# A change to a kernel

A Trainium2 kernel in raw Bass. Each change is traced through the code before it is run; then its result is given, and at the end why.

## The inputs

From the reference program:

~~~python
kernel_name = 'mk_gnn_resnorm_d2_gnn_r8_a1c2d4'
~~~

The reference program's inputs, by name, type and shape:

~~~text
x: float32 [6250, 128]
src: int32 [106250]
dst: int32 [106250]
edge_attr_128: float32 [106250, 128]
L0_gnn_W: float32 [256, 384]
L0_gnn_b: float32 [256]
L0_gnn_gamma: float32 [256]
L0_gnn_beta: float32 [256]
L1_gnn_W1: float32 [128, 64]
L1_gnn_b1: float32 [64]
L1_gnn_W2: float32 [64, 128]
L1_gnn_b2: float32 [128]
L1_gnn_gamma: float32 [128]
L1_gnn_beta: float32 [128]
~~~

## The kernel

This version passes the check below. Parts that the changes do not touch are left out, as marked.

~~~python
from contextlib import ExitStack
import concourse.bass as bass
from concourse import mybir
ALU = mybir.AluOpType
ACT = mybir.ActivationFunctionType
AX_X = mybir.AxisListType.X
F32 = mybir.dt.float32
BF16 = mybir.dt.bfloat16
I32 = mybir.dt.int32
I16 = mybir.dt.int16
F16 = mybir.dt.float16
PE_ENGINE = mybir.EngineType.PE
DVE_ENGINE = mybir.EngineType.DVE
SP_ENGINE = mybir.EngineType.SP
P = 128
N_NODES, N_EDGES, H = 6250, 106250, 128
# ... lines 17 to 25 left out
G = 8
SLOTS = -(-((N_EDGES + 2 * -(-BLOCKS // 2) * P) // P) // (2 * G)) * (2 * G)
N_GROUPS = SLOTS // G
# ... lines 29 to 35 left out
EARLY, EARLY_BLOCKS, EARLY_TILES = 34, 16, 300
PAIRS = -(-BLOCKS // 2)
KEYS = 2 * PAIRS
def wait(eng, semaphore, value):
    if not isinstance(value, int) or value > 0:
        eng.wait_ge(semaphore, value)
def settle(eng, turns):
    eng.sem_inc(turns, 1)
def groups(eng, front, back, n, slots, lag=1, head=None):
    def turn(g, s, use):
        if not isinstance(g, int) or g < n:
            front(g, s, use)
        if back is not None and not (isinstance(g, int) and g < lag):
            back(g - lag, (s - lag) % slots, use if s >= lag else use - 1)
    head = head or 2 * slots
    for g in range(head):
        turn(g, g % slots, g // slots + 1)
    with eng.Fori(head // slots, n // slots) as it:
        for s in range(slots):
            turn(slots * it + s, s, it + 1)
    if back is not None:
        for g in range(n, n + lag):
            turn(g, g % slots, g // slots + 1)
def build(nc, x, src, dst, edge, W, bias, gamma0, beta0, W1, b1, W2, b2, gamma1, beta1, out):
    ctx = ExitStack()
    with ctx:
        def sb(name, shape, dt):
            return ctx.enter_context(nc.sbuf_tensor(name, shape, dt))
        def sem(name):
            return ctx.enter_context(nc.semaphore(name))
# ... lines 66 to 70 left out
        early_d = nc.dram_tensor("early_d", (P, EARLY, G * (H + 1)), F32).ap()
# ... lines 72 to 93 left out
        arena = sb("arena", [P, ARENA], F32)
# ... lines 95 to 97 left out
        def tmp(shape, dt):
            n = 1
            for s in shape:
                n *= s
            words = n if dt in (F32, I32) else -(-n // 2)
            v = arena[:, cursor[0]:cursor[0] + words]
            cursor[0] += words
            assert cursor[0] <= ARENA, cursor[0]
            if dt != F32:
                v = v.bitcast(dt)
                if dt in (BF16, I16, F16):
                    v = v[:, 0:n]
            if len(shape) == 2:
                v = v.rearrange("p (a b) -> p a b", a=shape[0])
            elif len(shape) == 3:
                v = v.rearrange("p (a b c) -> p a b c", a=shape[0], b=shape[1])
            return v
        psum = ctx.enter_context(nc.psum_tensor("psum", [P, 8, 512], F32))
        def bank(i):
            return psum[:, i, :]
# ... lines 118 to 121 left out
        IN_SLOTS = 3
# ... lines 123 to 184 left out
        s_wt, s_we, s_xt, s_xe = sem("w_transposed"), sem("w_copied"), sem("x_transposed"), sem("x_copied")
# ... lines 186 to 215 left out
        with nc.Block() as block:
            @block.sync
            def _(sp):
# ... lines 219 to 228 left out
                def load(g, s):
                    sp.dma_start(e_buf[:, s, :, 0:H], edge_in[:, bass.ds(g * G_IN, G_IN), :]).then_inc(s_el[s], 16)
# ... lines 231 to 235 left out
                for b0 in range(0, BLOCKS, 7):
# ... lines 237 to 239 left out
                    for k in range(7):
                        sp.dma_start(rec_d[:, bass.ds(last[k], 1), :], zeros.unsqueeze(1)).then_inc(s_lz, 16)
# ... lines 242 to 257 left out
            def _(pool):
# ... lines 259 to 278 left out
                for ramp, first in ((iota256[:], 1), (iota1b[:], 1), (iota1h[:], 1), (iota_t[:, :, 0:TILE_RUN], 0)):
                    nc.gpsimd.iota(ramp, [[1, ramp.shape[1]]] if len(ramp.shape) == 2 else [[ramp.shape[2], ramp.shape[1]], [1, ramp.shape[2]]],
                                   base=first, channel_multiplier=0, allow_small_or_imprecise_dtypes=True).then_inc(s_const, 1)
# ... lines 282 to 285 left out
                def scatter(it1, s):
# ... lines 287 to 289 left out
                    for k in range(G_IN):
                        nc.gpsimd.indirect_dma_start(rec_rows, bass.IndirectOffsetOnAxis(e_idx[:, s, k:k + 1], 0),
# ... lines 292 to 302 left out
                nc.gpsimd.indirect_dma_start(rec_rows, bass.IndirectOffsetOnAxis(row_i[0:TAIL, T_IN:T_ALL], 0),
# ... lines 304 to 308 left out
            def _(act):
                act.wait_ge(s_wt, 1)
                nc.scalar.activation(wabT, bank(4), ACT.Copy).then_inc(s_we, 1)
                nc.scalar.activation(weT[:], bank(5)[:, 0:Z], ACT.Copy).then_inc(s_we, 1)
                def xt(b):
# ... lines 314 to 316 left out
                    nc.scalar.activation(xT[:, b % 2, :], x_bank(b), ACT.Copy).then_inc(s_xe, 1)
                def tables(b):
# ... lines 319 to 321 left out
                    nc.scalar.activation(b_f[:, b % 2, :], bank(4 + b % 2)[:, Z:2 * Z], ACT.Copy).then_inc(s_bc, 1)
                    nc.scalar.activation(aparts[:, b, 0, :], bank(4 + b % 2)[:, 0:Z], ACT.Copy).then_inc(s_p[0], 1)
                    act.wait_ge(s_m[0], b + 1)
                    nc.scalar.activation(aparts[:, b, 1, :], bank(4 + b % 2)[:, 0:Z], ACT.Copy).then_inc(s_p[1], 1)
# ... lines 326 to 328 left out
                    nc.scalar.activation(aparts[:, b, 2, :], bank(4 + b % 2)[:, 0:Z], ACT.Copy).then_inc(s_p[2], 1)
                    act.wait_ge(s_bc, b + 1)
                    act.dma_start(b_tab[b * P:(b + 1) * P, :], b_f[:, b % 2, :]).then_inc(s_bst[b % 2], 16)
                def fill(g, s, used):
# ... lines 333 to 335 left out
                    cols = bass.ds(g * G_IN, G_IN)
                    nc.scalar.activation(e_buf[:, s, :, H:H + 1].bitcast(I32).rearrange("p g a -> p (g a)"), dst_i[:, cols], ACT.Copy).then_inc(s_er[s], 1)
                    nc.scalar.activation(e_buf[:, s, :, H + 1:H + 2].rearrange("p g a -> p (g a)"), loc1[:, cols], ACT.Copy).then_inc(s_er[s], 1)
                    nc.scalar.activation(e_idx[:, s, :], row_i[:, cols], ACT.Copy).then_inc(s_er[s], 1)
# ... lines 340 to 349 left out
                first = g // IN_SLOTS
                act.wait_ge(s_dl0, 32)
                nc.scalar.activation(t_buf[:, H:H + 1].bitcast(I32), dst_i[:, T_IN:T_ALL], ACT.Copy).then_inc(s_tr, 1)
                nc.scalar.activation(t_buf[:, H + 1:H + 2], loc1[:, T_IN:T_ALL], ACT.Copy).then_inc(s_tr, 1)
                def distance(t, k):
                    if not isinstance(t, int) or t >= HOTS:
                        act.wait_ge(s_lane, t + (1 - HOTS))
                    nc.scalar.activation(off_lane[:, k % HOTS, :], iota1h[:], ACT.Square, bias=lane_f[:, bass.ds(t, 1)]).then_inc(s_off, 1)
                def lanes(b):
                    act.wait_ge(s_card, 5 * b + 5)
                    distance(b * G_IN, 0)
                    for k in range(G_IN):
# ... lines 362 to 364 left out
                        if not isinstance(b, int) or t >= HOTS:
                            act.wait_ge(s_list, t + (1 - HOTS))
                        act.wait_ge(s_off, t + 1)
                        for i, v in enumerate((v_a, v_b)):
                            last = nc.scalar.activation(hot_lane[:, k % HOTS, i, :], off_lane[:, k % HOTS, :], ACT.Relu, bias=v[:, bass.ds(t, 1)], scale=-2048.0)
                        last.then_inc(s_lane, 1)
                with act.Fori(first, FILLED) as it:
# ... lines 372 to 393 left out
            def _(dve):
# ... lines 395 to 399 left out
                def hot(dest, hi, b):
                    n = dest.shape[1]
                    return nc.vector.tensor_tensor(by_col(dest), hi[:, bass.ds(b * G_IN, G_IN)].unsqueeze(1).broadcast_to([P, n // G_IN, G_IN]),
# ... lines 403 to 427 left out
                def early_enough():
                    after(nc.vector.tensor_scalar(early_key, tend[:, PAIRS - 1:PAIRS], float(G * EARLY), None, ALU.is_ge))
# ... lines 430 to 503 left out
                def hots(t, s, used):
                    if used is not None:
                        dve.wait_ge(s_list, used)
                    nc.vector.tensor_scalar(hot_tile[:, s, :].rearrange("p (a b) -> p a b", b=TILE_RUN), iota_t[:, :, 0:TILE_RUN],
                                            tile_f[:, bass.ds(t, 1)], None, ALU.is_equal).then_inc(s_hot, 1)
                def places(b):
                    cols = bass.ds(b * G_IN, G_IN)
# ... lines 511 to 550 left out
                after(nc.vector.tensor_scalar(l1_idx[:, 0:G * EARLY], l1_idx[:, 0:G * EARLY], early_key, None, ALU.add))
            @block.tensor
            def _(pe):
# ... lines 554 to 560 left out
                def transpose(b):
                    if b >= 2:
                        pe.wait_ge(s_xe, b - 1)
                    nc.tensor.transpose(x_bank(b), x_sb[:, b, :], ident[:]).then_inc(s_xt, 1)
                def product(b):
                    if b + 1 < BLOCKS:
                        transpose(b + 1)
                    pe.wait_ge(s_xe, b + 1)
# ... lines 569 to 603 left out
                def running(upto, first):
                    sums = RUNNING[:, 0:upto.shape[1] // G_IN]
                    return nc.tensor.matmul(sums, onesb, by_col(upto)[:, :, G_IN - 1], start=first, stop=True, skip_group_check=True)
# ... lines 607 to 624 left out
                def rank_dst(b, first):
# ... lines 626 to 630 left out
                    running(upto_d, first).then_inc(s_rnd, 1)
# ... lines 632 to 642 left out
                pe.wait_ge(s_xe, BLOCKS)
# ... lines 644 to 652 left out
        YG, YS = 4, 4
        Y_GROUPS = SLOTS // YG
        rec = tmp([YS, YG, REC], F32)
        bg = tmp([YS, YG, Z], F32)
        zb = tmp([YS, YG, Z], F32)
        hot = tmp([YS, YG, P], BF16)
        hotT = tmp([YS, YG, P], BF16)
        eT = tmp([2, YG, P], F32)
        zt = tmp([YS, 2, YG * P], F32)
        sq_junk = tmp([2, YG * P], F32)
        sums = tmp([4, Y_GROUPS], F32)
        totals = tmp([4], F32)
        assert cursor[0] <= APARTS_AT, (cursor[0], APARTS_AT)
        CG, CS = 5, 4
        CHUNKS = Y_GROUPS // CG
        assert Y_GROUPS % CG == 0 and CHUNKS % CS == 0
        ZL_AT = ARENA - CS * CG * Z * YG * P // P
        zl = arena[:, ZL_AT:ARENA].rearrange("p (g h n) -> p g h n", h=2, n=YG * P)
        AHEAD = 3
        s_zl = [sem(f"z_loaded{i}") for i in range(CS)]
        def piece(j):
            at = (j + 1) % CS * CG
            return slice(at, at + CG)
        assert ZL_AT + CG * Z * YG >= APARTS_AT
        s_rl = [sem(f"rec_loaded{i}") for i in range(YS)]
        s_bg = [sem(f"b_gathered{i}") for i in range(YS)]
        s_zs = [sem(f"z_stored{i}") for i in range(YS)]
# ... lines 680 to 684 left out
        with nc.Block() as block:
            @block.sync
            def _(sp):
# ... lines 688 to 690 left out
                def load(g, s, use):
                    wait(sp, s_bg[s], (use - 1) * (16 * YG))
# ... lines 693 to 696 left out
                    sp.dma_start(rec[:, s, :, :], rec_d[:, bass.ds(g * YG, YG), :]).then_inc(s_rl[s], 16)
                groups(sp, load, None, Y_GROUPS, YS)
                sp.wait_ge(s_zp, 2 * Y_GROUPS)
                for s in range(YS):
                    sp.wait_ge(s_zs[s], 16 * len(range(s, AHEAD * CG, YS)))
                for j in range(AHEAD):
                    sp.dma_start(zl[:, piece(j), :, :].rearrange("p g h n -> p g (h n)"), z_d[:, j * CG:(j + 1) * CG, :]).then_inc(s_zl[j], 16)
            @block.gpsimd
            def _(pool):
                def gather(g, s, use):
# ... lines 707 to 709 left out
                    for k in range(YG):
                        nc.gpsimd.indirect_dma_start(bg[:, s, k, :], None, b_tab,
                                                     bass.IndirectOffsetOnAxis(rec[:, s, k, H:H + 1].bitcast(I32), 0)).then_inc(s_bg[s], 16)
                groups(pool, gather, None, Y_GROUPS, YS)
                for s in range(YS):
                    pool.wait_ge(s_bg[s], (Y_GROUPS // YS) * 16 * YG)
            @block.vector
            def _(dve):
                def hots(g, s, use):
                    wait(dve, s_rl[s], use * 16)
                    wait(dve, s_oht, g - 3)
                    for k in range(YG):
                        last = nc.vector.tensor_scalar(hot[:, s, k, :], iota1b[:], rec[:, s, k, H + 1:H + 2], None, ALU.is_equal)
                    last.then_inc(s_oh, 1)
                def add(g, s, use):
                    wait(dve, s_bg[s], use * (16 * YG))
# ... lines 726 to 730 left out
                def behind(g, s, use):
                    wait(dve, s_et, g + 1)
                    wait(dve, s_zp, 2 * g - 2)
                    nc.vector.tensor_copy(eT[:, s % 2, :, :].rearrange("p g n -> p (g n)"), bank(1)).then_inc(s_ee, 1)
                    if not (isinstance(g, int) and g == 0):
                        add(g - 1, (s - 1) % YS, use if s >= 1 else use - 1)
                groups(dve, hots, behind, Y_GROUPS, YS)
                add(Y_GROUPS - 1, (Y_GROUPS - 1) % YS, (Y_GROUPS - 1) // YS + 1)
                n = [0]
                def after(ins):
                    n[0] += 1
                    ins.then_inc(s_fc, 1)
                    dve.wait_ge(s_fc, n[0])
                dve.wait_ge(s_gb, 32)
                dve.wait_ge(s_zc, 2 * Y_GROUPS)
                dve.wait_ge(s_sq, 2 * Y_GROUPS)
                mean, ex2, var = stat[:, 8:10], stat[:, 10:12], stat[:, 12:14]
                after(nc.vector.tensor_reduce(totals, sums, op=ALU.add, axis=AX_X))
                after(nc.vector.tensor_scalar(mean, totals[:, 0:2], 1.0 / N_EDGES, None, ALU.mult))
                after(nc.vector.tensor_scalar(ex2, totals[:, 2:4], 1.0 / N_EDGES, None, ALU.mult))
                after(nc.vector.tensor_tensor(var, mean, mean, ALU.mult))
                after(nc.vector.tensor_tensor(var, ex2, var, ALU.subtract))
                after(nc.vector.tensor_scalar(var, var, 0.0, BN_EPS, ALU.max, ALU.add))
                dve.wait_ge(s_fin, 1)
                after(nc.vector.reciprocal(ex2, var))
                after(nc.vector.tensor_tensor(bn_s, ex2, stat[:, 4:6], ALU.mult))
                after(nc.vector.tensor_tensor(mean, mean, bn_s, ALU.mult))
                after(nc.vector.tensor_tensor(bn_t, stat[:, 6:8], mean, ALU.subtract))
                after(nc.vector.tensor_scalar(stat[:, 4:5], bn_s[:, 1:2], -1.0, None, ALU.mult))
                after(nc.vector.tensor_scalar(stat[:, 5:6], bn_t[:, 1:2], -1.0, None, ALU.mult))
                after(nc.vector.memset(stat[:, 6:7], 2.0 ** -64))
            @block.scalar
            def _(act):
                def copies(g, s, use):
                    wait(act, s_rl[s], use * 16)
                    nc.scalar.activation(srcloc[:, bass.ds(g * YG, YG)], rec[:, s, :, H + 1:H + 2].rearrange("p g a -> p (g a)"), ACT.Copy).then_inc(s_sl, 1)
                    wait(act, s_oht, g + 1)
                    wait(act, s_zp, 2 * g - 6)
                    nc.scalar.activation(hotT[:, s, :, :].rearrange("p g n -> p (g n)"), bank(0).bitcast(BF16)[:, 0:YG * P], ACT.Copy).then_inc(s_ohe, 1)
                def keep(g, s, use):
                    wait(act, s_zs[s], (use - 1) * 16)
                    for h in range(2):
                        wait(act, s_zt, 2 * g + (h + 1))
                        nc.scalar.activation(zt[:, s, h, :], zt_bank(s, h), ACT.Copy, accum_out=sums[:, h, bass.ds(g, 1)]).then_inc(s_zc, 1)
                    for h in range(2):
                        wait(act, s_zc, 2 * g + (h + 1))
                        wait(act, s_sq, 2 * g + (h - 1))
# ... lines 778 to 785 stand in the diff
            def _(pe):
                def transposes(g, s, use):
                    wait(pe, s_oh, g + 1)
                    wait(pe, s_ohe, g)
                    for k in range(YG):
                        last = nc.tensor.transpose(bank(0).bitcast(BF16)[:, k * P:(k + 1) * P], hot[:, s, k, :], identb[:])
                    last.then_inc(s_oht, 1)
                    wait(pe, s_rl[s], use * 16)
                    wait(pe, s_ee, g)
                    for k in range(YG):
                        last = nc.tensor.transpose(bank(1)[:, k * P:(k + 1) * P], rec[:, s, k, 0:H], ident[:])
                    last.then_inc(s_et, 1)
                def product(g, s, use):
                    _, blocks = nc.values_load_multi_w_load_instructions(
                        blk_row[0:1, 0, bass.ds(g * YG, YG)], engines=[PE_ENGINE], min_val=0, max_val=BLOCKS - 1,
                        skip_runtime_bounds_check_because="the ids are clamped when made")
                    wait(pe, s_ohe, g + 1)
                    wait(pe, s_ee, g + 1)
                    for q in range(2):
                        wait(pe, s_za, 2 * g + (q - 1))
                        for a in range(2):
                            k = 2 * q + a
                            zp = bank(3 + q % 2)[:, a * Z:(a + 1) * Z]
                            nc.tensor.matmul(zp, eT[:, s % 2, k, :], weT[:], start=True, stop=False)
                            for part in range(3):
                                rhs = aparts[:, bass.ds(blocks[k], 1), part, :].rearrange("p a z -> p (a z)")
                                last = nc.tensor.matmul(zp, hotT[:, s, k, :], rhs, start=False, stop=(part == 2))
                        last.then_inc(s_zp, 1)
                def turn_over(g, s, use):
                    for h in range(2):
                        wait(pe, s_zc, 2 * g + (h - 3))
                        if h == 0:
                            wait(pe, s_za, 2 * g + 2)
                        for k in range(YG):
                            last = nc.tensor.transpose(zt_bank(s, h)[:, k * P:(k + 1) * P], zb[:, s, k, h * H:(h + 1) * H], ident[:])
                        last.then_inc(s_zt, 1)
                def behind(g, s, use):
                    product(g, s, use)
                    if not (isinstance(g, int) and g == 0):
                        turn_over(g - 1, (s - 1) % YS, use if s >= 1 else use - 1)
                groups(pe, transposes, behind, Y_GROUPS, YS)
                turn_over(Y_GROUPS - 1, (Y_GROUPS - 1) % YS, (Y_GROUPS - 1) // YS + 1)
        fresh()
        agg = tmp([BLOCKS + 3, H], F32)
        x_ring = tmp([2, G, H + 1], F32)
# ... lines 831 to 837 stand in the diff
            sem(n) for n in ("sigmoid", "one_less_sigmoid", "v_scaled", "logs", "softplus", "messageT", "hot32",
                             "message_transposed", "message_copied", "segment_product", "segment_added", "zero_weights"))
        PAUSE = EARLY_TILES // (CG * YG) // CS + 1
        assert EARLY_TILES == (PAUSE * CS - 1) * CG * YG
        def chunks(eng, step, pause=None, after_steps=0):
            for c in range(CS):
                step(c, c, 0)
            with eng.Fori(1, PAUSE) as it:
                for j in range(CS):
                    step(CS * it + j, j, it)
            if pause is not None:
                for j in range(after_steps):
                    step(CS * PAUSE + j, j, PAUSE)
                pause()
                for j in range(after_steps, CS if after_steps else 0):
                    step(CS * PAUSE + j, j, PAUSE)
            with eng.Fori(PAUSE + (1 if after_steps else 0), CHUNKS // CS) as it:
                for j in range(CS):
                    step(CS * it + j, j, it)
        def chunk_half(j, h):
            return zl[:, piece(j), h, :]
        def ring(j, g):
            return (CG * j + g) % 4
        fresh(after_ring)
        x1 = tmp([BLOCKS, H + 1], F32)
        norms = []
        def norm_arrays():
            norms.append([tmp([BLOCKS], F32) for _ in range(6)] + [tmp([BLOCKS, 6], F32), tmp([BLOCKS, 2], F32)])
        norm_arrays()
        xb = tmp([2, G, H + 1], F32)
        gi = tmp([4, G], I32)
        agg1 = tmp([2 * PAIRS, H + 1], F32)
        enh = tmp([BLOCKS, H], F32)
        scr0 = enh
        x1b = tmp([BLOCKS, H], F32)
        hT = tmp([2, 512], F32)
        w1s = tmp([64], F32)
        b1s = tmp([1], F32)
        fresh(BLOCKS * H)
        gb = tmp([2, H], F32)
        w2s = tmp([H], F32)
        assert cursor[0] <= (BLOCKS + 3) * H
        s_xs = sem("x1_stored")
        eps = stat[:, 14:15]
# ... lines 882 to 886 left out
        class Norm:
# ... lines 888 to 897 left out
                for b in BY_DVE[i]:
                    last = nc.vector.bn_aggr(self.two[:, b, :], self.six[:, b, :])
                last.then_inc(self.dve, 1)
            def dve_root(self, i):
                nc.vector.wait_ge(self.act, 5 * i + 5)
                nc.vector.reciprocal(self.root[:, PARTS[i]], self.deviation[:, PARTS[i]]).then_inc(self.inverted, 1)
                nc.vector.wait_ge(self.inverted, 2 * i + 1)
                a = span(BY_ACT[i])
                nc.vector.tensor_tensor(self.less_scaled[:, a], self.less_mean[:, a], self.root[:, a], ALU.mult).then_inc(self.inverted, 1)
            def act_stats(self, i, y, junk):
                a = span(BY_ACT[i])
                for b in BY_ACT[i]:
                    last = nc.scalar.activation(junk[:, b, :], y[:, b, 0:H], ACT.Copy, accum_out=self.total[:, b:b + 1])
                last.then_inc(self.act, 1)
                nc.scalar.wait_ge(self.act, 5 * i + 1)
                nc.scalar.activation(self.less_mean[:, a], self.total[:, a], ACT.Copy, scale=-1.0 / H).then_inc(self.act, 1)
                nc.scalar.wait_ge(self.act, 5 * i + 2)
                for b in BY_ACT[i]:
                    last = nc.scalar.activation(junk[:, b, :], y[:, b, 0:H], ACT.Square, bias=self.less_mean[:, b:b + 1],
                                                accum_out=self.squares[:, b:b + 1])
                last.then_inc(self.act, 1)
            def act_root(self, i):
                d, a = span(BY_DVE[i]), span(BY_ACT[i])
                nc.scalar.wait_ge(self.act, 5 * i + 3)
                nc.scalar.activation(self.deviation[:, a], self.squares[:, a], ACT.Sqrt, bias=eps, scale=1.0 / H).then_inc(self.act, 1)
                nc.scalar.wait_ge(self.dve, 2 * i + 2)
                nc.scalar.activation(self.deviation[:, d], self.two[:, d, 1:2].rearrange("p b a -> p (b a)"), ACT.Sqrt, bias=eps).then_inc(self.act, 1)
            def dve_scale(self, i, y, dest, written):
                for b in BY_DVE[i]:
                    last = nc.vector.tensor_scalar(dest[:, b, 0:H], y[:, b, 0:H], self.two[:, b, 0:1], self.root[:, b:b + 1], ALU.subtract, ALU.mult)
                last.then_inc(written, 1)
            def act_scale(self, i, y, dest, written):
                nc.scalar.wait_ge(self.inverted, 2 * i + 2)
                for b in BY_ACT[i]:
                    last = nc.scalar.activation(dest[:, b, 0:H], y[:, b, 0:H], ACT.Identity, bias=self.less_scaled[:, b:b + 1], scale=self.root[:, b:b + 1])
                last.then_inc(written, 1)
        norm0 = Norm("norm0", norms[0])
        s_x1w, s_x1a, s_t1, s_t1c = sem("x1_by_dve"), sem("x1_by_act"), sem("x1_transposed"), sem("x1T_copied")
        CH = [(b, min(4, BLOCKS - b)) for b in range(0, BLOCKS, 4)]
        x1T = agg
        s_eps = sem("eps_made")
        flat = x_sb[:].rearrange("p b f -> p (b f)")
        x1e = flat[:, 0:EARLY_BLOCKS * (H + 1)].rearrange("p (b f) -> p b f", f=H + 1)
        x_ring2 = flat[:, 0:2 * G * (H + 1)].rearrange("p (s k f) -> p s k f", s=2, k=G)
# ... lines 942 to 954 stand in the diff
        s_xb2 = [sem(f"early_loaded{i}") for i in range(2)]
        s_gi, s_hg, s_sg, s_fg = sem("list_columns"), sem("hot_by_dst"), sem("average_product"), sem("average_added")
        s_m1, s_m1c, s_m2, s_m2c = (sem(n) for n in ("mlp1", "mlp1_relu", "mlp2", "mlp2_copied"))
        s_xb, s_h1 = sem("x1_and_beta"), sem("h_row_of_ones")
        HEAD = 4
        DIRECT = N_GROUPS - EARLY
        ROUNDS = EARLY // 2
        RING = 6
        assert 4 * HEAD >= len(CH) + 2 and EARLY % 2 == 0 and DIRECT >= 4 * ROUNDS and 6 * G % RING == 0
        def first_tile(kind, n):
            return n * G if kind == "early" else n * G + EARLY * G
        def turns(eng, step):
            def round_of(i):
                before = (6 * i - 1, 5, "direct", 4 * i - 1)
                order = (("early", 2 * i, 0, i + 1), ("direct", 4 * i, 0, i + 1), ("direct", 4 * i + 1, 1, i + 1),
                         ("early", 2 * i + 1, 1, i + 1), ("direct", 4 * i + 2, 2, i + 1), ("direct", 4 * i + 3, 3, i + 1))
                for place, (kind, n, s, use) in enumerate(order):
                    step(6 * i + place, place, kind, n, s, use, None if isinstance(i, int) and i == 0 and place == 0 else before)
                    before = (6 * i + place, place, kind, n)
            for i in range(HEAD):
                round_of(i)
            with eng.Fori(HEAD, ROUNDS) as it:
                round_of(it)
            before = (6 * ROUNDS - 1, 5, "direct", 4 * ROUNDS - 1)
            for j, n in enumerate(range(4 * ROUNDS, DIRECT)):
                step(6 * ROUNDS + j, j, "direct", n, n % XS, n // XS + 1, before)
                before = (6 * ROUNDS + j, j, "direct", n)
        with nc.Block() as block:
            @block.sync
            def _(sp):
# ... lines 985 to 990 stand in the diff
                def store_early():
                    sp.wait_ge(s_x1e, 1)
                    sp.dma_start(x1_tab[ROWS:ROWS + EARLY_BLOCKS * P, :].rearrange("(b p) f -> p b f", p=P), x1e).then_inc(s_xs, 16)
                chunks(sp, load, store_early, CS - 1)
                for i, part in enumerate(PARTS):
                    sp.wait_ge(s_x1w, i + 1)
                    sp.wait_ge(s_x1a, i + 1)
                    sp.dma_start(x1_tab[0:ROWS, :].rearrange("(b p) f -> p b f", p=P)[:, part, :], x1[:, part, :]).then_inc(s_xs, 16)
                sp.wait_ge(s_fl, CHUNKS * CG + 2)
                sp.dma_start(w1s, W1).then_inc(s_wl, 16)
                sp.dma_start(w2s[0:64, :], W2).then_inc(s_wl, 16)
                sp.dma_start(w2s[64:65, :], b2.rearrange("(a n) -> a n", a=1)).then_inc(s_wl, 16)
                with nc.allow_non_contiguous_dma(reason="a column, once"):
                    sp.dma_start(b1s[0:64, :], b1.rearrange("(p a) -> p a", a=1)).then_inc(s_wl, 16)
# ... lines 1005 to 1011 stand in the diff
                sp.wait_ge(s_wl, 16 * 6)
            @block.gpsimd
            def _(pool):
                nc.gpsimd.memset(eps, LN_EPS).then_inc(s_eps, 1)
# ... lines 1016 to 1035 stand in the diff
                pool.wait_ge(s_xs, 48)
                settle(pool, s_turn)
                def gather(n, s, use):
                    wait(pool, s_gi, n + 1)
                    if s < 2:
                        wait(pool, s_sg, 24 * (2 * use) + (8 * s - 80))
                    else:
                        wait(pool, s_sg, 24 * (2 * use) + (8 * s - 72))
                    settle(pool, s_turn)
                    rows(s)
                groups(pool, gather, None, 4 * ROUNDS, XS, head=XS)
                for n in range(4 * ROUNDS, DIRECT):
                    pool.wait_ge(s_gi, n + 1)
                    before = n - XS
                    pool.wait_ge(s_sg, 8 * (3 * (before // 2) + 2 + before % 2 if before < 4 * ROUNDS else 2 * ROUNDS + before + 1))
                    rows(n % XS)
            @block.scalar
            def _(act):
                def copies(c, j):
# ... lines 1055 to 1062 stand in the diff
                        wait(act, s_zl[j + i], it * 16 + 16)
                        u, v = chunk_half(j + i, 0), chunk_half(j + i, 1)
                        nc.scalar.activation(u, u, ACT.Sigmoid, bias=bn_t[:, 0:1], scale=bn_s[:, 0:1]).then_inc(s_sig, 1)
                        wait(act, s_spl, c + (i - 1))
                        nc.scalar.activation(ex[:, i, :, :], v, ACT.Sigmoid, bias=stat[:, 5:6], scale=stat[:, 4:5]).then_inc(s_q, 1)
                        if i == 0 and not first:
                            copies(c - 2, (j - 2) % CS)
                    for i in range(2):
                        v = chunk_half(j + i, 1)
                        wait(act, s_q, c + (i + 1))
                        nc.scalar.activation(v, v, ACT.Identity, bias=bn_t[:, 1:2], scale=bn_s[:, 1:2]).then_inc(s_v, 1)
                    for i in range(2):
                        nc.scalar.activation(ex[:, i, :, :], ex[:, i, :, :], ACT.Ln, bias=stat[:, 6:7]).then_inc(s_lg, 1)
                        if i == 0 and not first:
                            copies(c - 1, (j - 1) % CS)
                for c in range(0, CS, 2):
                    pair(c, c, 0)
                with act.Fori(1, CHUNKS // CS) as it:
                    for j in range(0, CS, 2):
                        pair(CS * it + j, j, it)
                for c in (CHUNKS - 2, CHUNKS - 1):
                    copies(c, c % CS)
                act.wait_ge(s_fl, CHUNKS * CG + 2)
                act.wait_ge(s_eps, 1)
                norm0.act_stats(0, agg, scr0)
                norm0.act_root(0)
                norm0.act_stats(1, agg, scr0)
                norm0.act_root(1)
                for i in range(2):
                    norm0.act_scale(i, agg, x1, s_x1a)
                act.wait_ge(s_xs, 16)
                for c, (b0, nb) in enumerate(CH):
                    act.wait_ge(s_t1, c + 1)
                    nc.scalar.activation(x1T[:, b0:b0 + nb, :].rearrange("p b n -> p (b n)"), bank(c % 2)[:, 0:nb * P], ACT.Copy).then_inc(s_t1c, 1)
                def columns(n, s, use):
                    if not (isinstance(n, int) and n < XS):
                        act.wait_ge(s_xe[s], (use - 1) * (16 * G) + EARLY_IN[s])
                    nc.scalar.activation(gi[:, s, :], l1_idx[:, bass.ds(n * G + EARLY * G, G)], ACT.Copy).then_inc(s_gi, 1)
                    if not isinstance(n, int):
                        return
                    if 1 <= n <= len(CH):
                        relu(n - 1)
                    if 2 <= n <= len(CH) + 1:
                        enhanced(n - 2)
                def relu(c):
                    nb = CH[c][1]
                    act.wait_ge(s_m1, c + 1)
                    if c >= 2:
                        act.wait_ge(s_m2, c - 1)
                    nc.scalar.activation(hT[0:64, c % 2, 0:nb * P], bank(6)[0:64, 0:nb * P], ACT.Relu, bias=b1s[0:64, :]).then_inc(s_m1c, 1)
                def enhanced(c):
                    b0, nb = CH[c]
                    act.wait_ge(s_m2, c + 1)
                    nc.scalar.activation(enh[:, b0:b0 + nb, :].rearrange("p b n -> p (b n)"), bank(7)[:, 0:nb * P], ACT.Copy, scale=ALPHA).then_inc(s_m2c, 1)
                groups(act, columns, None, DIRECT, XS, head=4 * HEAD)
            @block.vector
            def _(dve):
                def adds(c):
                    _, firsts = nc.values_load_multi_w_load_instructions(
                        blk_row[0:1, 0, :].rearrange("a (g k) -> a g k", k=YG)[:, bass.ds(c * CG, CG), 0], engines=[DVE_ENGINE], min_val=0, max_val=BLOCKS - 1,
                        skip_runtime_bounds_check_because="the ids are clamped when made")
                    return firsts
                def add(c, j, g, first):
                    n, r = c * CG + g, ring(j, g)
                    wait(dve, s_sc, n + 1)
                    wait(dve, s_fl, n + 2)
                    dest = agg[:, bass.ds(first, YG), :].rearrange("p a f -> p (a f)")
                    nc.vector.tensor_tensor(dest, bank(4 + r), dest, ALU.add).then_inc(s_fl, 1)
                def hots(c, g):
                    wait(dve, s_sc, c * CG + (g - CG + 1))
                    for k in range(YG):
                        t = (c * CG + g) * YG + k
                        last = nc.vector.tensor_scalar(hotf[:, g, k, :], iota1, srcloc[:, bass.ds(t, 1)], None, ALU.is_equal)
                    last.then_inc(s_hf, 1)
                def step(c, j, it):
# ... lines 1138 to 1144 left out
                    before = not (isinstance(c, int) and c == 0)
                    if before:
                        firsts = adds(c - 1)
                    for g in range(CG):
# ... lines 1149 to 1160 left out
                def normalise_early():
                    dve.wait_ge(s_fl, EARLY_TILES // YG + 2)
# ... lines 1163 to 1182 left out
                for g in range(CG):
                    add(CHUNKS - 1, (CHUNKS - 1) % CS, g, firsts[g])
                dve.wait_ge(s_fl, CHUNKS * CG + 2)
# ... lines 1186 to 1192 left out
                def pairs_of(kind, n):
                    _, pairs = nc.values_load_multi_w_load_instructions(
                        blk_row[0:1, 1, bass.ds(first_tile(kind, n), G)], engines=[DVE_ENGINE], min_val=0, max_val=PAIRS - 1,
                        skip_runtime_bounds_check_because="the ids are clamped when made")
                    return pairs
                def pair_add(u, place, k, pair):
                    wait(dve, s_sg, 8 * u + (k + 1))
                    wait(dve, s_fg, 8 * u + (k + 1))
                    dest = agg1.rearrange("p (c h) f -> p c (h f)", h=2)[:, bass.ds(pair, 1), :].rearrange("p a f -> p (a f)")
                    nc.vector.tensor_tensor(dest, bank((8 * place + k) % RING)[:, 0:2 * (H + 1)], dest, ALU.add).then_inc(s_fg, 1)
                def hots_and_adds(u, place, kind, n, s, use, before):
                    if before is not None:
                        pairs = pairs_of(*before[2:])
                    wait(dve, s_sg, 8 * u - 8)
                    for k in range(G):
                        t = first_tile(kind, n) + k
                        last = nc.vector.tensor_scalar(hotg[:, place % 2, k, :], iota256[:], l1_loc[:, bass.ds(t, 1)], None, ALU.is_equal)
                        if before is not None:
                            if k == G - 1:
                                last.then_inc(s_hg, 1)
                            pair_add(*before[0:2], k, pairs[k])
                    if before is None:
                        last.then_inc(s_hg, 1)
                dve.sem_inc(s_fg, 1)
                nc.vector.memset(hT[64:65, :, :], 1.0).then_inc(s_h1, 1)
                dve.wait_ge(s_wl, 16 * 6)
                nc.vector.tensor_tensor(x1b, x1[:, :, 0:H], gb[:, 1, :].unsqueeze(1).broadcast_to([P, BLOCKS, H]), ALU.add).then_inc(s_xb, 1)
                turns(dve, hots_and_adds)
                pairs = pairs_of("direct", DIRECT - 1)
                for k in range(G):
                    pair_add(2 * ROUNDS + DIRECT - 1, DIRECT - 1 - 4 * ROUNDS, k, pairs[k])
            @block.tensor
            def _(pe):
                def back(c, j, g):
                    n, r = c * CG + g, ring(j, g)
                    if g == 0:
                        pe.wait_ge(s_msgT, c + 1)
                    wait(pe, s_mc, n - 3)
                    for k in range(YG):
                        last = nc.tensor.transpose(bank(r)[:, k * P:(k + 1) * P], zl[:, piece(j).start + g, 0, k * P:(k + 1) * P], ident[:])
                    last.then_inc(s_mt, 1)
                def segment(c, j, g):
                    n, r = c * CG + g, ring(j, g)
                    _, window = nc.values_load_multi_w_load_instructions(
                        blk_row[0:1, 2, bass.ds(n * YG, YG)], engines=[PE_ENGINE], min_val=0, max_val=YG - 1,
                        skip_runtime_bounds_check_because="every block has a tile, so four tiles in a row lie in four blocks in a row")
                    wait(pe, s_fl, n - 1)
                    nc.tensor.matmul(bank(4 + r), zerob, identb[:].unsqueeze(1).broadcast_to([P, YG, P]), start=True, stop=False, skip_group_check=True)
                    wait(pe, s_mc, n + 1)
# ... lines 1242 to 1251 stand in the diff
                        if g >= LAG:
                            segment(c, j, g - LAG)
                        elif not (isinstance(c, int) and c == 0):
                            segment(c - 1, (j - 1) % CS, g - LAG + CG)
                pe.wait_ge(s_zw, 1)
                chunks(pe, step)
                for g in range(CG - LAG, CG):
                    segment(CHUNKS - 1, (CHUNKS - 1) % CS, g)
                for c, (b0, nb) in enumerate(CH):
                    pe.wait_ge(s_x1w, 1 if b0 + nb <= PARTS[0].stop else 2)
                    pe.wait_ge(s_x1a, 1 if b0 + nb <= PARTS[0].stop else 2)
                    if c >= 2:
                        pe.wait_ge(s_t1c, c - 1)
                    for k in range(nb):
                        last = nc.tensor.transpose(bank(c % 2)[:, k * P:(k + 1) * P], x1[:, b0 + k, 0:H], ident[:])
                    last.then_inc(s_t1, 1)
                def mlp1(c):
                    b0, nb = CH[c]
                    if c >= 1:
                        pe.wait_ge(s_m1c, c)
                    nc.tensor.matmul(bank(6)[0:64, 0:nb * P], w1s, x1T[:, b0:b0 + nb, :].rearrange("p b n -> p (b n)"),
                                     start=True, stop=True).then_inc(s_m1, 1)
                def mlp2(c):
                    nb = CH[c][1]
                    pe.wait_ge(s_m1c, c + 1)
                    if c >= 1:
                        pe.wait_ge(s_m2c, c)
                    for k in range(nb):
                        last = nc.tensor.matmul(bank(7)[:, k * P:(k + 1) * P], hT[0:65, c % 2, k * P:(k + 1) * P], w2s[0:65, :], start=True, stop=True)
                    last.then_inc(s_m2, 1)
                def product(u, place, kind, n, s, use, before):
                    if kind == "direct" and isinstance(n, int) and n < len(CH):
                        mlp1(n)
                    if kind == "direct" and isinstance(n, int) and 1 <= n <= len(CH):
                        mlp2(n - 1)
                    wait(pe, s_hg, u + 1)
                    if kind == "early":
                        wait(pe, s_xb2[s], use * 16)
                    else:
                        wait(pe, s_xe[s], use * (16 * G) + EARLY_IN[s])
                    rows = xb[:, s, :, :] if kind == "early" else ring_slot(s)
                    for k in range(G):
                        wait(pe, s_fg, 8 * u + (k + 2 - RING))
# ... lines 1295 to 1399 left out
~~~

## The check

Each version is built for the chip and then run in the instruction-level simulator with its race detector on. The run must end, and the outputs must be finite and agree with the reference within bounds. A version can fail by a data race, a semaphore race, a deadlock, NaN or inf, wrong values, a read of memory that it has not written, or a refusal by the build. The simulator fills memory that was never written with NaN and refuses most reads of bytes that still belong to an earlier tile.

## Change 1, to the kernel above

~~~diff
--- before.py
+++ after.py
@@ -778,8 +778,6 @@
                         nc.scalar.activation(sq_junk[:, h, :], zt[:, s, h, :], ACT.Square, accum_out=sums[:, 2 + h, bass.ds(g, 1)]).then_inc(s_sq, 1)
                     act.dma_start(z_d[:, bass.ds(g, 1), :], zt[:, s, :, :].rearrange("p h n -> p (h n)").unsqueeze(1)).then_inc(s_zs[s], 16)
                 groups(act, copies, keep, Y_GROUPS, YS, lag=3)
-                for s in range(YS):
-                    act.wait_ge(s_zs[s], (Y_GROUPS // YS) * 16)
                 act.wait_ge(s_fc, 6)
                 nc.scalar.activation(stat[:, 12:14], stat[:, 12:14], ACT.Sqrt).then_inc(s_fin, 1)
             @block.tensor
@@ -831,7 +829,7 @@
         after_ring = cursor[0]
         ex = tmp([2, CG, YG * P], F32)
         hotf = tmp([CG, YG, P], F32)
-        msg = tmp([4, YG * P], F32)
+        msg = tmp([CG, YG * P], F32)
         zerob = tmp([P], BF16)
         assert cursor[0] <= ZL_AT
         (s_sig, s_q, s_v, s_lg, s_spl, s_msgT, s_hf, s_mt, s_mc, s_sc, s_fl, s_zw) = (
@@ -942,13 +940,15 @@
         XS = 4
         def ring_slot(s):
             return x_ring[:, s, :, :] if s < 2 else x_ring2[:, s - 2, :, :]
+        def ring_half(i):
+            return x_ring if i == 0 else x_ring2
         rest = flat[:, EARLY_BLOCKS * (H + 1):]
         six = rest[:, 0:EARLY_BLOCKS * 6].rearrange("p (b f) -> p b f", f=6)
         two = rest[:, EARLY_BLOCKS * 6:EARLY_BLOCKS * 8].rearrange("p (b f) -> p b f", f=2)
         ve, re, te = (rest[:, EARLY_BLOCKS * i:EARLY_BLOCKS * (i + 1)] for i in (8, 9, 10))
         s_ek, s_x1e = sem("early_chain"), sem("early_x1")
         s_xe = [sem(f"x1_gathered{i}") for i in range(XS)]
-        s_be = [sem(f"early_stored{i}") for i in range(XS)]
+        s_be = [sem(f"early_stored{i}") for i in range(2)]
         EARLY_IN = [len(range(i, EARLY, XS)) * (16 * G) for i in range(XS)]
         s_wl = sem("w12_loaded")
         hotg = flat[:, BLOCKS * H - 4 * G * P:].rearrange("p (s k n) -> p s k n", s=2, k=G)
@@ -985,6 +985,9 @@
                 def load(c, j, it):
                     if isinstance(c, int) and c < AHEAD:
                         return
+                    if isinstance(c, int) and c == AHEAD:
+                        for s in range(YS):
+                            sp.wait_ge(s_zs[s], (Y_GROUPS // YS) * 16)
                     wait(sp, s_mt, CG * c - CG * (CS - 1))
                     settle(sp, s_sp_turn)
                     sp.dma_start(zl[:, piece(j), :, :].rearrange("p g h n -> p g (h n)"), z_d[:, bass.ds(c * CG, CG), :]).then_inc(s_zl[j], 16)
@@ -1005,7 +1008,7 @@
                 for i, v in enumerate((gamma1, beta1)):
                     sp.dma_start(gb[:, i, :], v.rearrange("(a n) -> a n", a=1).broadcast_to([P, H])).then_inc(s_wl, 16)
                 for n in range(EARLY):
-                    sp.wait_ge(s_be[n % XS], (n // XS + 1) * 16)
+                    sp.wait_ge(s_be[n // 2 % 2], (n // 4 + 1) * 16)
                     if n >= 2:
                         sp.wait_ge(s_sg, 24 * n - 40)
                     sp.dma_start(xb[:, n % 2, :, :].rearrange("p k f -> p (k f)"), early_d[:, n, :]).then_inc(s_xb2[n % 2], 16)
@@ -1016,20 +1019,22 @@
                 ready = nc.gpsimd.value_load(need[0:1, 0:1], min_val=16, max_val=48)
                 pool.wait_ge(s_xs, ready)
                 settle(pool, s_turn)
-                def keep(g):
-                    pool.wait_ge(s_xe[g % XS], (g // XS + 1) * (16 * G))
-                    pool.dma_start(early_d[:, g, :], ring_slot(g % XS).rearrange("p k f -> p (k f)")).then_inc(s_be[g % XS], 16)
+                def keep(q):
+                    for g in (2 * q, 2 * q + 1):
+                        pool.wait_ge(s_xe[g % XS], (g // XS + 1) * (16 * G))
+                    pool.dma_start(early_d[:, 2 * q:2 * q + 2, :].rearrange("p g c -> p (g c)"),
+                                   ring_half(q % 2).rearrange("p s k f -> p (s k f)")).then_inc(s_be[q % 2], 16)
                 for g in range(EARLY):
-                    if g >= XS:
-                        pool.wait_ge(s_be[g % XS], g // XS * 16)
+                    if g >= XS and g % 2 == 0:
+                        pool.wait_ge(s_be[g // 2 % 2], g // XS * 16)
                     for k in range(G):
                         nc.gpsimd.indirect_dma_start(ring_slot(g % XS)[:, k, :], None, x1_tab,
                                                      bass.IndirectOffsetOnAxis(l1_idx[:, g * G + k:g * G + k + 1], 0)).then_inc(s_xe[g % XS], 16)
-                    if g >= 1:
-                        keep(g - 1)
-                keep(EARLY - 1)
-                for i in range(XS):
-                    pool.wait_ge(s_be[i], len(range(i, EARLY, XS)) * 16)
+                    if g >= 2 and g % 2 == 0:
+                        keep(g // 2 - 1)
+                keep(EARLY // 2 - 1)
+                for i in range(2):
+                    pool.wait_ge(s_be[i], len(range(i, EARLY // 2, 2)) * 16)
                 def rows(s):
                     for k in range(G):
                         nc.gpsimd.indirect_dma_start(ring_slot(s)[:, k, :], None, x1_tab, bass.IndirectOffsetOnAxis(gi[:, s, k:k + 1], 0)).then_inc(s_xe[s], 16)
@@ -1055,8 +1060,8 @@
                     for g in range(CG):
                         n, r = c * CG + g, ring(j, g)
                         wait(act, s_mt, n + 1)
-                        wait(act, s_sc, n - 3)
-                        nc.scalar.activation(msg[:, r, :], bank(r), ACT.Copy).then_inc(s_mc, 1)
+                        wait(act, s_sc, n - 4)
+                        nc.scalar.activation(msg[:, g, :], bank(r), ACT.Copy).then_inc(s_mc, 1)
                 def pair(c, j, it):
                     first = isinstance(c, int) and c == 0
                     for i in range(2):
@@ -1242,10 +1247,10 @@
                     wait(pe, s_hf, n + 1)
                     slots = bank(4 + r).rearrange("p (w n) -> p w n", n=P)
                     for k in range(YG):
-                        last = nc.tensor.matmul(slots[:, bass.ds(window[k], 1), :].rearrange("p a n -> p (a n)"), hotf[:, g, k, :], msg[:, r, k * P:(k + 1) * P],
+                        last = nc.tensor.matmul(slots[:, bass.ds(window[k], 1), :].rearrange("p a n -> p (a n)"), hotf[:, g, k, :], msg[:, g, k * P:(k + 1) * P],
                                                 start=False, stop=(k == YG - 1), skip_group_check=True)
                     last.then_inc(s_sc, 1)
-                LAG = 3
+                LAG = 4
                 def step(c, j, it):
                     for g in range(CG):
                         back(c, j, g)
~~~

### Trace

1. The diff by hunk.
 - Block two, ACT: the closing waits on `s_zs[0..3]` are removed (stores `zt` -> `z_d`).
 - `msg` grows from 4 to CG=5 slots, 512 more words.
 - `ring_half` is new, and `s_be` shrinks from 4 semaphores to 2.
 - SP `load`: at c == 3 it waits for every `s_zs`.
 - SP early reload: new `s_be` index and value.
 - Pool: `keep(q)` stores two groups at once, with new waits.
 - ACT `copies`: `msg` is indexed by g, wait `s_sc` n-4.
 - PE: `segment` reads `msg[:, g]`, LAG 3 -> 4.

2. Sizes: BLOCKS=49, Z=256, SLOTS=880, Y_GROUPS=220, CHUNKS=44, EARLY=34, N_GROUPS=110.

3. Pool stores. Gather g writes slot g%4, and half q%2 holds groups 2q and 2q+1.
 - keep(0) is issued after gather 2. Gather 4 waits `s_be[0]` >= 16, which is store 0. Gather 5 sits behind that same wait.
 - keep(1) follows gather 4, and gather 6 waits `s_be[1]` >= 16.
 - At g=32 the wait is 128 on `s_be[0]`: q=0,2,...,14 gives eight stores. keep(15) follows gather 32, and keep(16) comes after the loop.
 - Final waits are 9*16 and 8*16, matching 17 stores.
 
 Each `keep` waits on `s_xe` of both groups. The next store on a semaphore is issued only after a wait for the previous one, so increments cannot mix.

4. SP reload. n=0 and n=1 wait `s_be[0]` >= 16. n=2 waits `s_be[1]` >= 16. n=33 gives index 0, value 9*16, which is store 16. Shapes: both sides are 2*8*129 elements, and `x_ring` and `x_ring2` are each contiguous. These close.

5. Does `msg` reuse race? Copy n writes slot n%5, last read by segment n-5. `wait(act, s_sc, n - 4)` means segments 0 to n-5 are complete. For n=5 the wait is 1, segment 0. `segment` waits `s_mc` n+1 before reading. Ordered.

6. PE order with LAG 4: back n, then segment n-4. For c=0, segment 0 follows back 4. For c=1, g=0..3 give segments (0,1)..(0,4), and g=4 gives (1,0). The tail `range(CG - LAG, CG)` runs 1..4 of chunk 43, so every segment runs once.

7. Can this order deadlock? Copy n needs segment n-5, issued right after back n-1. Back n needs copy n-4, which needs back n-4 and segment n-9, both already issued. Segment m needs add m-4 (`s_fl` m-1, with two counts ahead), and that add needs segment m-4. On ACT, copies(14) come in pair 16 after load 16. SP issues loads 16, 17 and 18 before `store_early`, needing backs through chunk 14 at most. No cycle there.

8. DVE `hots(c, 1)` and the add of (c-1, 1) need segment (c-1, 1), which now follows back(c, 0) and so needs `s_msgT` >= c+1. With LAG 3 the first such dependence was g=2. If DVE made chunk c's message only after g=1, that would hang. The lines placing the message are left out, so this stays open; a message made before the loop is harmless.

9. PSUM: transposes still use banks 0..3 behind `s_mc` n-3, and products use banks 4..7 behind `s_fl`. Nothing there moved.

10. The removed wait. Consumers of `z_d`: block two loads groups 0..14 after its own waits. In block three, c=3 now waits for 55*16 on each `s_zs`, before any group from 15 on is read. The DRAM read is covered.

11. The same stores also read `zt` in SBUF. Who protects those bytes? Stores 216..219 use `zt` slots 0..3 and are issued late on ACT. `keep` waits only `(use - 1) * 16`, the previous store in that slot. Their completion was waited on only by the removed lines. `s_fc`, `s_zc` and `s_sq` track compute and not the DMA.

12. Layout in words, offsets from each phase's start, taking REC as about 130 (its line is left out):
 - Block two: rec 2080, bg to 6176, zb to 10272, hot to 11296, hotT to 12320, eT to 13344, `zt` 13344..17440.
 - Block three after `fresh()`: agg to 6656, x_ring to 8720, ex to 13840, `hotf` 13840..16400, `msg` to 18960.
 
 A different REC could shift block two's by some words, but `zt` lies inside the ex/hotf/msg span either way.

13. Is the first `hotf` write ordered after the stores? In `hots(0, g)` the wait is `s_sc` <= 0, so nothing is emitted. Its operands are iota and `srcloc`. Chunks 0..2 are loaded without the new SP wait, which begins only at c=3, on SP. So neither `hotf`, nor the first `ex` and `msg` writes for chunks 0..2, hang on `s_zs`.

14. Does the block boundary close it? The Trainium skill's DMA page says a DMA's completion is known only by its full semaphore count, and that the issuing queue gives no such order. An engine barrier after ACT has issued the stores therefore does not show that `zt` has been read. The ACT sqrt and DVE chain make an overlap in time less likely but order nothing. Whether the boundary drains DMAs is not printed.

15. Space: block three gains 512 words against `assert cursor[0] <= ZL_AT`. ARENA is left out, so the limit `ZL_AT` cannot be formed.

16. Weighing: the pooled stores and the `msg` ring count out correctly. The hang of step 8 and the space of step 15 rest on unseen lines. The strongest finding is the last `zt` stores, still reading SBUF that DVE's `hotf` and ACT's `ex` overwrite in the next block with no wait between. The forecast is a data race there, with a pass possible if the block end orders outstanding DMAs.

Verdict before the run: it fails with a data race (chance of passing: 33 in 100).

### Result

The version failed with a data race.

~~~text
RaceCondition: Single-core race (core 0)
WRITE(arena) without proper synchronization with prior op READ(arena) that updates z_stored0 to 880, but this WRITE only waited on z_stored0 >= 864. The prior op is SDMA packets on HWDGE queue of Activation (qActDynamicHW) engines 0,1,2,3,4,5,6,7,8,9,10,11,12,13,14,15 (#265 on engine 0).
Prior Instruction I-7927 : ACT DMACopy out=[dt.float32@z_d_set:R[Activation_tmp_7925][[225280, 128], [1, 1024]], R64[Activation_bcreg1_lo:Activation_bcreg1_hi]] in=[dt.float32@arena_set+13344:[[39560, 128], [1, 1024]], R64[Activation_bcreg1_lo:Activation_bcreg1_hi]] queue=qActDynamicHW mode=Copy oob_is_err=True cce_op=AluOpType.bypass single_packet=False ant_dge_precooked=True  update:S[z_stored0]+=16
Current Instruction I-11266 : ACT Activation out=[dt.float32@arena_set+11280:[[39560, 128], [1, 2560]]] in=[dt.float32@arena_set+29832:[[39560, 128], [1024, 5], [1, 512]], dt.float32@stat_set+5:[[16, 128], [1, 1]], dt.float32@stat_set+4:[[16, 128], [1, 1]], 0] func=ActivationFunctionType.Sigmoid  update:S[one_less_sigmoid]++1
~~~

## Trying a fix

Steps 11 to 14 found it: `z_stored0` needs 880, but ACT waited only for 864. I-11266 writes `ex` words 11280 to 13840 over `zt` slot 0 at 13344. Waiting after `s_fin`, before the block ends, also shields `hotf` and `msg` without delaying Sqrt.

~~~diff
--- before.py
+++ after.py
@@ -781,4 +781,6 @@
                 act.wait_ge(s_fc, 6)
                 nc.scalar.activation(stat[:, 12:14], stat[:, 12:14], ACT.Sqrt).then_inc(s_fin, 1)
+                for s in range(YS):
+                    act.wait_ge(s_zs[s], (Y_GROUPS // YS) * 16)
             @block.tensor
             def _(pe):
~~~

All 55 stores per slot reach 880 before ACT leaves block two, and the passing version relied on the same ACT waits and block end to protect `hotf` and `msg`. The stores precede the wait and need nothing later, so it cannot hang. The space assert has already passed in the build. The remaining risk is step 8: LAG 4 may deadlock if the left-out DVE lines build the message between the adds. Chance of passing: 84 in 100.

The patched version passed the check.

The run confirms that the race is gone and that nothing behind it fails; no chip ran the patched version. The patch cures the fault. It gives up the last stores' overlap with the next block, and likely leaves SP's waits at chunk 3 redundant. ACT could wait before its first `ex` write instead.

## Why change 1 failed

The rule is in the Trainium skill's page on DMA: only the full semaphore count shows that a DMA is done, not issue order. Before the change, ACT held that count before the block ended, and the block end passed the order on to DVE. A chip has no printed order either, so a late store could send overwritten `zt` to `z_d`; the finalising chain makes that overlap unlikely in time (not run).

The trace in hindsight. The forecast was right. Steps 11 to 13 decided it. One detail of step 13 is false: of the `msg` writes only those of chunk 0 are free of `s_zs`. `copies(1)` and `copies(2)` stand on ACT behind the wait on `s_zl[3]`, and SP issues that load only after its full `s_zs` waits. The first `ex` writes of chunks 0 to 2, those of the Sigmoid, are free as it says; the Ln over chunk 2's half comes after that wait. The conclusion of step 13 stands.

The message confirms step 12's assumed REC through the address of `zt`, and it names the `ex` write. The `hotf` write that step 13 put first is likely exposed too, but is not named. Step 14's doubt is settled: in the checker the block end does not wait for these ACT stores by itself. With the full wait on ACT before it, the patched version shows no race on `hotf`.

The patched version keeps LAG 4 and the larger `msg`, so steps 8 and 15 hide no hang or refusal in the simulator. Steps 8 and 15, and step 13 for `hotf`, rested on left-out lines.

To carry over. When a wait for outgoing DMAs is moved to a later consumer of their DRAM destination, check also who next overwrites their SBUF source, including arena views under other names in the next block. A full wait ordered before that first write covers the source too.
